# A change to a kernel

A Trainium2 kernel in Tile. Each change is traced through the code before it is run; then its result is given, and at the end why.

## The reference

~~~python
import numpy as np
import jax
import jax.numpy as jnp
def _softmax(x, axis=-1):
    return jax.nn.softmax(x, axis=axis)
def _gelu(x):
    return jax.nn.gelu(x, approximate=True)
def _silu(x):
    return jax.nn.silu(x)
def _sigmoid(x):
    return jax.nn.sigmoid(x)
def _layernorm(x, axis=-1, eps=1e-05):
    m = jnp.mean(x, axis=axis, keepdims=True)
    v = jnp.var(x, axis=axis, keepdims=True)
    return (x - m) / jnp.sqrt(v + eps)
def _scatter_add(tgt, idx, src, axis=0):
    return tgt.at[idx].add(src)
def _segment_sum(src, seg, n):
    return jax.ops.segment_sum(src, seg, n)
kernel_name = 'mk_gnn_preln_d2_gnn_r8_21e7b8'
def setup_inputs(seed: int=0):
    np.random.seed(seed)
    _w = jnp.asarray
    def _rec_inputs():
        import jax
        import jax.numpy as jnp
        _gk = jax.random.key(seed)
        x = -0.0002117 + 1 * jax.random.normal(jax.random.fold_in(_gk, 1), (12500, 256), jnp.float32)
        src = jax.random.randint(jax.random.fold_in(_gk, 2), (200000,), 0, 12500, jnp.int32)
        dst = jnp.minimum((12500 * jax.random.uniform(jax.random.fold_in(_gk, 3), (200000,)) ** 2.0).astype(jnp.int32), 99999)
        _o = jnp.argsort(dst, stable=True)
        src = src[_o]
        dst = dst[_o]
        edge_weight = jax.random.uniform(jax.random.fold_in(_gk, 13), (200000,), jnp.float32, 0.0, 1)
        edge_weight1 = jax.random.uniform(jax.random.fold_in(_gk, 14), (200000, 1), jnp.float32, 0.0, 1)
        return (x, src, dst, edge_weight, edge_weight1)
    x, src, dst, edge_weight, edge_weight1 = _rec_inputs()
    def _L0_gnn_setup():
        import jax, jax.numpy as jnp
        import numpy as np
        N_NODES = 12500
        N_EDGES = 400000
        IN_DIM = 256
        OUT_DIM = 256
        key = jax.random.key(seed)
        k1, k2, k3, k4, k5 = jax.random.split(key, 5)
        x = jax.random.normal(k1, (N_NODES, IN_DIM), dtype=jnp.float32)
        limit = np.sqrt(6.0 / (IN_DIM + OUT_DIM)).astype(np.float32)
        weight = jax.random.uniform(k2, (IN_DIM, OUT_DIM), dtype=jnp.float32, minval=-limit, maxval=limit)
        values = jax.random.uniform(k3, (N_EDGES,), dtype=jnp.float32)
        row = jnp.sort(jax.random.randint(k4, (N_EDGES,), 0, N_NODES, dtype=jnp.int32))
        col = jax.random.randint(k5, (N_EDGES,), 0, N_NODES, dtype=jnp.int32)
        return {'x': x, 'weight': weight, 'values': values, 'row': row, 'col': col}
    _L0_gnn_all = _L0_gnn_setup()
    _L0_gnn_in = {k: v for k, v in _L0_gnn_all.items() if k in ('weight',)}
    del _L0_gnn_all
    def _L1_gnn_setup():
        import jax, jax.numpy as jnp
        import numpy as np
        BS = 512
        EMBED = 256
        NHEAD = 8
        HDIM = EMBED // NHEAD
        E = BS * BS
        def _xavier(key, shape):
            lim = float(np.sqrt(6.0 / (shape[0] + shape[1])))
            return jax.random.uniform(key, shape, jnp.float32, -lim, lim)
        key = jax.random.key(seed)
        ks = jax.random.split(key, 6)
        feats = jax.random.normal(ks[0], (BS, EMBED), jnp.float32)
        dst = jnp.repeat(jnp.arange(BS), BS)
        src = jnp.tile(jnp.arange(BS), BS)
        edge_index = jnp.stack([src, dst], axis=1).astype(jnp.int32)
        edge_attr = jnp.zeros((E, 1), jnp.float32)
        return {'feats': feats, 'edge_index': edge_index, 'edge_attr': edge_attr, 'Wq': _xavier(ks[1], (EMBED, EMBED)), 'bq': jnp.zeros((EMBED,), jnp.float32), 'Wk': _xavier(ks[2], (EMBED, EMBED)), 'bk': jnp.zeros((EMBED,), jnp.float32), 'Wv': _xavier(ks[3], (EMBED, EMBED)), 'bv': jnp.zeros((EMBED,), jnp.float32), 'Wo': _xavier(ks[4], (EMBED, EMBED)), 'bo': jnp.zeros((EMBED,), jnp.float32)}
    _L1_gnn_all = _L1_gnn_setup()
    _L1_gnn_in = {k: v for k, v in _L1_gnn_all.items() if k in ('Wq', 'bq', 'Wk', 'bk', 'Wv', 'bv', 'Wo', 'bo')}
    del _L1_gnn_all
    return {'x': x, 'src': src, 'dst': dst, 'edge_weight': edge_weight, 'edge_weight1': edge_weight1, 'L0_gnn_weight': _L0_gnn_in['weight'], 'L1_gnn_Wq': _L1_gnn_in['Wq'], 'L1_gnn_bq': _L1_gnn_in['bq'], 'L1_gnn_Wk': _L1_gnn_in['Wk'], 'L1_gnn_bk': _L1_gnn_in['bk'], 'L1_gnn_Wv': _L1_gnn_in['Wv'], 'L1_gnn_bv': _L1_gnn_in['bv'], 'L1_gnn_Wo': _L1_gnn_in['Wo'], 'L1_gnn_bo': _L1_gnn_in['bo']}
def reference(x, src, dst, edge_weight, edge_weight1, L0_gnn_weight, L1_gnn_Wq, L1_gnn_bq, L1_gnn_Wk, L1_gnn_bk, L1_gnn_Wv, L1_gnn_bv, L1_gnn_Wo, L1_gnn_bo):
    import jax
    import jax.numpy as jnp
    def _L0_gnn_ref(x, weight, values, row, col):
        import jax, jax.numpy as jnp
        import numpy as np
        N_NODES = 12500
        N_EDGES = 400000
        IN_DIM = 256
        OUT_DIM = 256
        h = x @ weight
        msgs = values[:, None] * h[col]
        out = jax.ops.segment_sum(msgs, row, num_segments=N_NODES)
        return out
    def _L1_gnn_ref(feats, edge_index, edge_attr, Wq, bq, Wk, bk, Wv, bv, Wo, bo):
        import jax, jax.numpy as jnp
        import numpy as np
        BS = 512
        EMBED = 256
        NHEAD = 8
        HDIM = EMBED // NHEAD
        E = BS * BS
        def _xavier(key, shape):
            lim = float(np.sqrt(6.0 / (shape[0] + shape[1])))
            return jax.random.uniform(key, shape, jnp.float32, -lim, lim)
        bs = feats.shape[0]
        scale = 1.0 / np.sqrt(HDIM)
        q = (feats @ Wq.T + bq).reshape(bs, NHEAD, HDIM).transpose(1, 0, 2)
        k = (feats @ Wk.T + bk).reshape(bs, NHEAD, HDIM).transpose(1, 0, 2)
        v = (feats @ Wv.T + bv).reshape(bs, NHEAD, HDIM).transpose(1, 0, 2)
        r, c = (edge_index[:, 0], edge_index[:, 1])
        qe = q[:, c, :]
        ke = k[:, r, :]
        ve = v[:, r, :]
        sim = jnp.einsum('hed,hed->eh', qe, ke) * scale
        m = jax.ops.segment_max(sim, c, num_segments=bs)
        p = jnp.exp(sim - m[c])
        s = jax.ops.segment_sum(p, c, num_segments=bs)
        attn = p / s[c]
        out_e = attn.T[..., None] * ve
        out_e = out_e.transpose(1, 0, 2).reshape(-1, NHEAD * HDIM)
        agg = jax.ops.segment_sum(out_e, c, num_segments=bs)
        return agg @ Wo.T + bo
    edge_index_t = jnp.stack([src, dst], axis=1)
    h = jnp.maximum(_layernorm(x, axis=-1), 0.0)
    x = x + _L0_gnn_ref(h, L0_gnn_weight, edge_weight, src, dst)
    h = jnp.maximum(_layernorm(x, axis=-1), 0.0)
    x = x + _L1_gnn_ref(h, edge_index_t, edge_weight1, L1_gnn_Wq, L1_gnn_bq, L1_gnn_Wk, L1_gnn_bk, L1_gnn_Wv, L1_gnn_bv, L1_gnn_Wo, L1_gnn_bo)
    return x
_drawn_inputs = setup_inputs
def setup_inputs(seed=0):
    import zlib
    import numpy as np
    out = dict(_drawn_inputs(seed))
    spreads = {'L1_gnn_bq': (0.0, 2.0),
     'L1_gnn_bk': (0.0, 2.0),
     'L1_gnn_bv': (0.0, 0.316),
     'L1_gnn_bo': (0.0, 0.316)}
    factors = {'L1_gnn_Wq': 8.0, 'L1_gnn_Wk': 8.0}
    for name, (base, spread) in spreads.items():
        noise = np.random.default_rng([zlib.crc32(name.encode()), seed]).standard_normal(out[name].shape)
        drawn = base * np.exp(spread * noise) if base else spread * noise
        out[name] = jnp.asarray(drawn.astype(out[name].dtype))
    for name, factor in factors.items():
        out[name] = (out[name] * factor).astype(out[name].dtype)
    return out
~~~

## The kernel

This version passes the check below. Parts that the changes do not touch are left out, as marked.

~~~python
from contextlib import ExitStack
import concourse.bass as bass
from concourse import mybir
from concourse.masks import make_identity
F32 = mybir.dt.float32
I32 = mybir.dt.int32
U8 = mybir.dt.uint8
I16 = mybir.dt.int16
ALU = mybir.AluOpType
AF = mybir.ActivationFunctionType
AX = mybir.AxisListType
PSUM = bass.MemoryType.PSUM
DRAM = bass.MemoryType.DRAM
N, E, D, H, DH = 12500, 200000, 256, 8, 32
P = 128
G = 512
W = G // P
# ... lines 18 to 20 left out
NPT = 3
NS = NPT * P
NB = 8
LAG = NB + 3
PRE = 3
ZC = 20
PRE0 = 4
HC = 4
# ... lines 29 to 32 left out
NJ, CB, CJ = 98, 2, 7
NR0 = P * NJ
# ... lines 35 to 39 left out
SW = 125
SCALE = float(DH) ** -0.5
def blk(g):
    return g // P, g % P
class Gnn:
    def __init__(self, tc, ins, out):
        self.tc, self.nc, self.i, self.out = tc, tc.nc, ins, out
    def consts(self, cp):
        nc = self.nc
        self.ident = cp.tile([P, P], F32, name="ident")
# ... lines 50 to 61 left out
        nc.vector.tensor_scalar(self.trash, self.pcol, float(N), None, op0=ALU.add)
# ... lines 63 to 72 left out
    def sort_consts(self, it, ic):
        nc, kp = self.nc, self.k0
# ... lines 75 to 81 left out
        self.turn = kp.tile([P, 7, P], F32, name="turn")
# ... lines 83 to 103 left out
        pc = self.tp.tile([P, G], F32, name="tps", bufs=2).rearrange("p (w e) -> p w e", e=P)
# ... lines 105 to 108 left out
    def prep_a(self, b):
        nc, cp, wp = self.nc, self.kp, self.wp
# ... lines 111 to 117 left out
        if b < NPT:
# ... lines 119 to 122 left out
            K = wp.tile([P, G], F32, name="K")
# ... lines 124 to 151 left out
    def sort(self, b):
        nc, wp, tp = self.nc, self.wp, self.tp
        K, V = self.KW
# ... lines 155 to 160 left out
        def stage(d, flip=False, kp=None, vp=None):
# ... lines 162 to 164 left out
            if kp is None:
                kp = tp.tile([P, G], F32, name="kp", bufs=1)[:, :G // 2].rearrange("p (n m) -> p n m", m=d)
                nc.scalar.copy(kp, c)
            else:
                kp = halves(kp, d, flip)[1]
# ... lines 170 to 174 left out
            K = wp.tile([P, G], F32, name="K")
# ... lines 176 to 182 left out
        def turned(t):
            ps = tp.tile([P, G], F32, name="tps", bufs=2)
            for w in range(W):
                nc.tensor.transpose(ps[:, w * P:(w + 1) * P], t[:, w * P:(w + 1) * P], self.ident)
            return ps
# ... lines 188 to 193 left out
        for k in range(10, 17):
            kt, vt = turned(K), turned(V)
            K = wp.tile([P, G], F32, name="K")
            nc.vector.tensor_tensor(K.rearrange("p (w e) -> p w e", e=P), kt.rearrange("p (w e) -> p w e", e=P),
                                    self.turn[:, k - 10][:, None, :].to_broadcast([P, W, P]), op=ALU.mult)
            V = wp.tile([P, G], F32, name="W")
# ... lines 200 to 206 left out
            K = wp.tile([P, G], F32, name="K")
            nc.scalar.copy(K, kt)
            V = wp.tile([P, G], F32, name="W")
# ... lines 210 to 232 left out
        br = tp.tile([P, G], F32, name="tps", bufs=2)[:, :P]
# ... lines 234 to 252 left out
        self.part[b] = dT, eT, sT, gs, cs
    def layernorm_relu(self, xt, h, r=P):
        mv = self.ln_stats(xt, r)
        sd = self.ln_root(mv, r)
        self.ln_scale(sd, mv, r)
        self.ln_norm(xt, h, sd, r)
    def ln_stats(self, xt, r):
        nc, wp = self.nc, self.wp
        st = wp.tile([P, 6], F32, name="st")
        nc.vector.bn_stats(st[:r], xt[:r])
        mv = wp.tile([P, 2], F32, name="mv", bufs=5)
        nc.vector.bn_aggr(mv[:r], st[:r])
        return mv
    def ln_root(self, mv, r):
        sd = self.wp.tile([P, 2], F32, name="sd", bufs=5)
        self.nc.scalar.activation(sd[:r, 0:1], mv[:r, 1:2], AF.Sqrt, bias=self.eps[:r])
        return sd
    def ln_scale(self, sd, mv, r):
        nc = self.nc
        nc.vector.reciprocal(sd[:r, 0:1], sd[:r, 0:1])
        nc.vector.scalar_tensor_tensor(sd[:r, 1:2], mv[:r, 0:1], -1.0, sd[:r, 0:1], op0=ALU.mult, op1=ALU.mult)
    def ln_norm(self, xt, h, sd, r):
        self.nc.scalar.activation(h[:r], xt[:r], AF.Relu, bias=sd[:r, 1:2], scale=sd[:r, 0:1])
    def load_l0(self, g):
        nc, wp = self.nc, self.wp
        b, p = blk(g)
        v = nc.sync.value_load(self.gi[b][p:p + 1, 0:1], min_val=0, max_val=N - P)
        xt = wp.tile([P, D], F32, name="xt")
        nc.sync.dma_start(xt, self.i["x"][bass.ds(v, P), :])
        sr = wp.tile([P, W, P], I16, name="sr")
        nc.sync.dma_start(sr.rearrange("p w e -> p (w e)"),
                          bass.AP(tensor=self.SR.tensor, offset=self.SR.offset + p * G, ap=[[0, P], [1, G]]))
        self.ld[g] = xt, sr
    def bank(self):
        return self.tp.tile([P, G], F32, name="pg", bufs=2)
    def group_l0(self, g):
        nc, wp = self.nc, self.wp
        p = blk(g)[1]
        xt, sr = self.ld.pop(g)
        h = wp.tile([P, D], F32, name="h", bufs=3)
        self.layernorm_relu(xt, h)
        pt = self.tp.tile([P, 2, P], F32, name="pt", bufs=1)
        for k in range(2):
            nc.tensor.transpose(pt[:, k], h[:, k * P:(k + 1) * P], self.ident)
        ht = wp.tile([P, 2, P], F32, name="ht", bufs=3)
        nc.scalar.copy(ht, pt)
        ph = self.bank()[:, :D]
        for k in range(2):
            nc.tensor.matmul(ph, ht[:, k], self.w0[:, k], start=(k == 0), stop=(k == 1))
        hw = wp.tile([P, D], F32, name="hw")
        nc.scalar.copy(hw, ph)
# ... lines 304 to 309 left out
        for w in range(W):
            nc.vector.tensor_scalar(oh[:, w], self.iop, self.cl0[:, p, w:w + 1], self.cew[:, p, w:w + 1],
                                    op0=ALU.is_equal, op1=ALU.mult)
            nc.vector.scalar_tensor_tensor(scr, S[:, w], 1.0, self.lower, op0=ALU.mult, op1=ALU.mult,
                                           accum_out=cnt[:, w:w + 1])
        tr = wp.tile([P, W], F32, name="tr", bufs=1)
        nc.vector.tensor_scalar(tr, cnt, 0.0, self.trash, op0=ALU.is_gt, op1=ALU.mult)
# ... lines 317 to 323 left out
        nc.scalar.copy(ct, pct)
        ms = wp.tile([P, W, D], F32, name="ms")
        for a in range(W // 2):
            pm = self.bank().rearrange("p (c d) -> p c d", d=D)
            for c in range(2):
                nc.tensor.matmul(pm[:, c], ct[:, 2 * a + c], hw, start=True, stop=True)
            nc.scalar.copy(ms[:, 2 * a:2 * a + 2], pm)
        for w in range(W):
            nc.gpsimd.indirect_dma_start(
                out=self.A[0], out_offset=bass.IndirectOffsetOnAxis(ap=idx[:, w:w + 1], axis=0),
                in_=ms[:, w], in_offset=None, compute_op=ALU.add)
        yield
    def hidden(self):
        nc, wp, tp = self.nc, self.wp, self.tp
        nt = (N + P - 1) // P
        X, Y, T = {}, {}, {}
        def rows(t, c):
            n = min(HC * P, N - c * HC * P) // P
            return t[c * HC * P:(c * HC + n) * P].rearrange("(k p) d -> p k d", p=P), n
        def load(c):
            X[c] = wp.tile([P, HC, D], F32, name="xh", bufs=3)
            v, n = rows(self.i["x"], c)
            nc.sync.dma_start(X[c][:, :n], v)
            if N - (c * HC + n) * P < P and n < HC:
                nc.sync.dma_start(X[c][:N % P, n], self.i["x"][N - N % P:N])
        def tile_of(i):
            return divmod(i, HC) + (min(P, N - i * P),)
        def stats(i):
            c, j, r = tile_of(i)
            if j == 0 and (c + 2) * HC < nt:
                load(c + 2)
            T[i] = {"mv": self.ln_stats(X[c][:, j], r)}
        def root(i):
            r = tile_of(i)[2]
            T[i]["sd"] = self.ln_root(T[i]["mv"], r)
        def scale(i):
            self.ln_scale(T[i]["sd"], T[i]["mv"], tile_of(i)[2])
        def norm(i):
            c, j, r = tile_of(i)
            h = T[i]["h"] = wp.tile([P, D], F32, name="h", bufs=3)
            self.ln_norm(X[c][:, j], h, T[i]["sd"], r)
        def turn(i):
            r = tile_of(i)[2]
            pt = T[i]["pt"] = tp.tile([P, 2, P], F32, name="pt", bufs=1)
            for k in range(2):
                nc.tensor.transpose(pt[:, k, :r], T[i]["h"][:r, k * P:(k + 1) * P], self.ident[:r, :r])
        def turned(i):
            r = tile_of(i)[2]
            ht = T[i]["ht"] = wp.tile([P, 2, P], F32, name="ht", bufs=3)
            nc.scalar.copy(ht[:, :, :r], T[i]["pt"][:, :, :r])
        def mult(i):
            r = tile_of(i)[2]
            ph = T[i]["ph"] = self.bank()[:, :D]
            for k in range(2):
                nc.tensor.matmul(ph[:r], T[i]["ht"][:, k, :r], self.w0[:, k], start=(k == 0), stop=(k == 1))
        def put(i):
            c, j, r = tile_of(i)
            if j == 0:
                Y[c] = wp.tile([P, HC, D], F32, name="yh")
            nc.scalar.copy(Y[c][:r, j], T.pop(i)["ph"][:r])
            if j == HC - 1 or i == nt - 1:
                v, n = rows(self.HW, c)
                nc.sync.dma_start(v, Y[c][:, :n])
                if r < P:
                    nc.sync.dma_start(self.HW[N - r:N], Y[c][:r, n])
        load(0)
        load(1)
        fs = ((turn, 4), (mult, 5), (stats, 0), (scale, 2), (root, 1), (norm, 3), (turned, 4), (put, 5))
# ... lines 392 to 396 left out
    def load_s(self, g):
        nc = self.nc
        b, p = blk(g)
        hg = self.hg[g] = self.wp.tile([P, W, D], F32, name="hg", bufs=PRE0 + 2)
        for w in range(W):
            nc.gpsimd.indirect_dma_start(out=hg[:, w], out_offset=None, in_=self.HW,
                                         in_offset=bass.IndirectOffsetOnAxis(ap=self.part[b][0][:, w * P + p:w * P + p + 1],
                                                                             axis=0))
    def onehot_s(self, g):
        b, p = blk(g)
        _, eT, sT, _, _ = self.part[b]
        oh = self.ohs[g] = self.wp.tile([P, W, P], F32, name="ohs")
        for w in range(W):
            c = slice(w * P + p, w * P + p + 1)
            self.nc.vector.tensor_scalar(oh[:, w], self.iop, sT[:, c], eT[:, c], op0=ALU.is_equal, op1=ALU.mult)
    def sum_s(self, g):
        nc = self.nc
        b, p = blk(g)
        oh, hg = self.ohs.pop(g), self.hg.pop(g)
        pg = self.pgs[g] = self.bank()[:, :D]
        for w in range(W):
            if p and w == W - 1:
                nc.tensor.matmul(pg[0:1], self.part[b][4][:, p:p + 1], self.wn[g - 1], start=False, stop=False)
            nc.tensor.matmul(pg, oh[:, w], hg[:, w], start=(w == 0), stop=(w == W - 1))
        self.wn.pop(g - 1, None)
# ... lines 422 to 428 stand in the diff
            wn = self.wn[g] = self.wp.tile([P, D], F32, name="wn")
# ... lines 430 to 438 stand in the diff
        xv = self.i["x"].rearrange("n d -> (n d)").rearrange("(p f) -> p f", p=P)
        n = N * D // P // ZC
        for j in range(ZC):
            s = slice(j * n, (j + 1) * n)
            yield lambda s=s: eng.dma_start(tv[:, s], xv[:, s])
    def zero_agg(self, z, eng):
        w = D + H
        q, m = divmod(N + P, P)
        nz = z.shape[1] // w
# ... lines 448 to 452 left out
    def prep_b(self):
        nc, cp, wp = self.nc, self.kp, self.wp
        self.wt = {}
        for n in ("q", "k", "v", "o"):
# ... lines 457 to 459 left out
            for k in range(2):
                for a in range(2):
                    nc.tensor.transpose(pw[:, k, a * P:(a + 1) * P], raw[:, a, k * P:(k + 1) * P], self.ident)
            self.wt[n] = pw
            if n in "kv":
                if n == "k":
                    self.wkv = self.wk.tile([P, 2, 2 * D], F32, name="wkv", bufs=1)
                o = self.wkv[:, :, (n == "v") * D:(n == "v") * D + D]
            else:
                t = (cp if n == "o" else self.wk).tile([P, 2, D], F32, name="wt" + n, bufs=1)
                self.wt[n] = t
                o = t
            nc.scalar.copy(o, pw)
        self.bias = self.wk.tile([P, 3, D], F32, name="bias", bufs=1)
        self.bo = cp.tile([P, D], F32, name="bo")
        for k, n in enumerate(("k", "v", "q", "o")):
            v = self.i["L1_gnn_b" + n]
            nc.sync.dma_start(self.bias[:, k] if n != "o" else self.bo, bass.AP(tensor=v.tensor, offset=v.offset, ap=[[0, P], [1, D]]))
    def rows(self, t, c, n):
        return t[:NR0].rearrange("(p j) d -> p j d", p=P)[:, c * n:(c + 1) * n]
    def project(self):
        nc, wp, tp = self.nc, self.wp, self.tp
        X, KV, Q, HT = {}, {}, {}, {}
        def head(i):
            c, j = divmod(i, CB)
            if j == 0:
                X[c] = wp.tile([P, CB, D], F32, name="x1", bufs=4)
                nc.sync.dma_start(X[c], self.rows(self.A[NPT], c, CB))
                KV[c] = wp.tile([P, CB, 2 * D], F32, name="kvo")
                Q[c] = wp.tile([P, CB, D], F32, name="qo")
            h = wp.tile([P, D], F32, name="h", bufs=4)
            self.layernorm_relu(X[c][:, j], h)
            pt = tp.tile([P, 2, P], F32, name="pt", bufs=2)
            for k in range(2):
                nc.tensor.transpose(pt[:, k], h[:, k * P:(k + 1) * P], self.ident)
            ht = HT[i] = wp.tile([P, 2, P], F32, name="ht", bufs=3)
            nc.scalar.copy(ht, pt)
        def tail(i):
            c, j = divmod(i, CB)
            ht = HT.pop(i)
            pkv = tp.tile([P, 2 * D], F32, name="pkv", bufs=2)
            pq = tp.tile([P, D], F32, name="pq", bufs=2)
            for k in range(2):
                nc.tensor.matmul(pkv, ht[:, k], self.wkv[:, k], start=(k == 0), stop=(k == 1))
            for k in range(2):
                nc.tensor.matmul(pq, ht[:, k], self.wt["q"][:, k], start=(k == 0), stop=(k == 1))
            nc.vector.tensor_add(KV[c][:, j], pkv, self.bias[:, 0:2].rearrange("p a d -> p (a d)"))
            nc.vector.tensor_add(Q[c][:, j], pq, self.bias[:, 2])
            if j == CB - 1:
                nc.scalar.dma_start(self.rows(self.KV, c, CB), KV.pop(c))
                nc.sync.dma_start(self.rows(self.Q, c, CB), Q.pop(c))
        with self.tc.manual_schedule(engines={mybir.EngineType.PE}):
            for i in range(NJ + 1):
                if i < NJ:
                    head(i)
                if i > 0:
                    tail(i - 1)
    def load_prev_rows(self, t, v, b):
# ... lines 518 to 525 left out
        else:
# ... lines 527 to 530 left out
            nc.sync.dma_start(t[r:r + 1, TAIL + 1:, None],
                              bass.AP(tensor=v.tensor, offset=v.offset + E - 1,
                                      ap=[[1, 1], [0, G - TAIL - 1], [1, 1]]))
    def prep_s(self, b):
        nc, wp = self.nc, self.wp
        ng = min(P, NG - b * P)
        df, gb = self.df[b], self.gb[b]
        base, last = gb[:, 1:2], gb[:, 2:3]
        pi = wp.tile([P, G], I32, name="pi", bufs=1)
        self.load_prev_rows(pi, self.i["dst"], b)
        pf = wp.tile([P, G], F32, name="pf", bufs=1)
        nc.vector.tensor_copy(pf, pi)
        sl = wp.tile([P, G], F32, name="sl", bufs=1)
        nc.vector.tensor_scalar(sl, df, base, None, op0=ALU.subtract)
        bad = wp.tile([P, G], F32, name="bad", bufs=1)
        nc.vector.tensor_scalar(bad, sl, float(QW - 1), None, op0=ALU.is_gt)
        nc.vector.tensor_scalar(sl, sl, 0.0, 255.0, op0=ALU.max, op1=ALU.min)
        su = wp.tile([P, G], U8, name="su", bufs=1)
        nc.vector.tensor_copy(su, sl)
        nc.sync.dma_start(self.SL[b * P:b * P + ng], su[:ng])
        top = wp.tile([P, 1], F32, name="top")
        nc.vector.tensor_sub(top, last, base)
        ne = wp.tile([P, 1], F32, name="ne")
        nc.vector.tensor_scalar(ne, top, 0.0, None, op0=ALU.not_equal)
        t = wp.tile([P, G], F32, name="t", bufs=1)
        nc.vector.tensor_scalar(t, sl, 0.0, float(QW), op0=ALU.is_equal, op1=ALU.mult)
        isl = wp.tile([P, G], F32, name="isl", bufs=1)
        nc.vector.tensor_scalar(isl, sl, top, ne, op0=ALU.is_equal, op1=ALU.mult)
        nc.vector.tensor_tensor(t, t, sl, op=ALU.max)
        nc.vector.scalar_tensor_tensor(sl, sl, float(QW + 1), isl, op0=ALU.subtract, op1=ALU.mult)
        nc.vector.tensor_sub(sl, sl, t)
        self.nsl[b] = self.kp.tile([P, P, W], F32, name=f"nsl{b}")
        self.cols(sl, ng, [self.nsl[b]])
        mk = wp.tile([P, G + 4], F32, name="mk", bufs=1)
        nc.vector.tensor_tensor(t, pf, df, op=ALU.not_equal)
        nc.vector.tensor_scalar(mk[:, :G], t, NEG, None, op0=ALU.mult)
        nc.vector.memset(mk[:, 0:1], NEG)
        nc.vector.memset(mk[:, G:], NEG)
        nc.sync.dma_start(self.MK[b * P:b * P + ng], mk[:ng])
        nc.sync.dma_start(self.PD[b * 2 * P:(b + 1) * 2 * P].rearrange("(p c) -> p c", c=2), gb[:, 1:3])
        nc.vector.tensor_tensor(t, pf, df, op=ALU.is_gt)
        nc.vector.tensor_tensor(bad, bad, t, op=ALU.max)
        nc.vector.tensor_reduce(self.fl[:, b, 1:2], bad, op=ALU.max, axis=AX.X)
        if b < NPT:
            return
        nc.vector.tensor_scalar(bad, self.l0r, float(P - 1), None, op0=ALU.is_gt)
        nc.vector.tensor_tensor(bad, bad, t, op=ALU.max)
        nc.vector.tensor_reduce(self.fl[:, b, 0:1], bad, op=ALU.max, axis=AX.X)
    def load_l1(self, g):
        nc, wp = self.nc, self.wp
        b, p = blk(g)
        i = g % SB
        if i == 0:
# ... lines 584 to 586 left out
            nc.sync.dma_start(sl[:, :ns].rearrange("p g e -> p (g e)"),
                              bass.AP(tensor=self.SL.tensor, offset=self.SL.offset + g * G, ap=[[0, QW], [1, ns * G]]))
            self.sb[g // SB] = qt, sl
        qt, sl = self.sb[g // SB]
        v = self.base[g] = nc.sync.value_load(self.gi[b][p:p + 1, 1:2], min_val=0, max_val=N - 1)
        nc.sync.dma_start(qt[:, i], self.Q[bass.ds(v, QW), :])
        kv = wp.tile([P, W, 2 * D], F32, name="kvt", bufs=LAG + PRE + 1)
        for w in range(W):
            nc.gpsimd.indirect_dma_start(out=kv[:, w], out_offset=None, in_=self.KV,
                                         in_offset=bass.IndirectOffsetOnAxis(ap=self.csi[b][:, p, w:w + 1], axis=0))
        self.ld[g] = qt[:, i], sl[:, i], kv
    def onehot_t(self, g):
        nc = self.nc
        oht = self.wp.tile([QW, W, P], F32, name="oht")
        sl = self.ld[g][1].rearrange("p (w e) -> p w e", w=W)
        nc.scalar.activation(oht, sl, AF.Abs, bias=self.npcol[:QW])
        nc.scalar.activation(oht, oht, AF.Relu, bias=1.0, scale=-1.0)
# ... lines 604 to 610 left out
        nc.scalar.activation(oh, oh, AF.Relu, bias=1.0, scale=-1.0)
        self.oh[g] = oh
    def similarity(self, g):
        nc, wp, tp = self.nc, self.wp, self.tp
        i = g % NB
        qt, _, kv = self.ld[g]
# ... lines 617 to 627 left out
    def softmax_steps(self, k):
        nc, wp, tp = self.nc, self.wp, self.tp
        nb = min(NB, NG - k * NB)
        R = nb * H
        T = {}
# ... lines 633 to 674 left out
    def weigh(self, g):
        kv, pv = self.ld.pop(g)[2], self.pv[g]
# ... lines 677 to 679 left out
    def aggregate(self, g):
        nc, wp, tp = self.nc, self.wp, self.tp
# ... lines 682 to 700 left out
        self.ld, self.sim, self.pb, self.oht, self.oh, self.pv, self.pg = {}, {}, {}, {}, {}, {}, {}
        self.sb, self.base = {}, {}
# ... lines 703 to 736 left out
    def merge_steps(self):
        nc, wp, tp = self.nc, self.wp, self.tp
# ... lines 739 to 742 left out
        T = {}
# ... lines 744 to 747 left out
        def loads():
# ... lines 749 to 751 left out
            nc.sync.dma_start(pdr, bass.AP(tensor=pd.tensor, offset=pd.offset, ap=[[0, P], [1, KB * P]]))
            nc.sync.dma_start(pdc[:, :, None], bass.AP(tensor=pd.tensor, offset=pd.offset, ap=[[1, P], [P, KB], [1, 1]]))
            T.update(pdr=pdr, S=S, pdc=pdc)
        def same():
# ... lines 756 to 760 left out
            for k in range(KB):
                nc.vector.tensor_scalar(S[:, k], pdr[:, k * P:(k + 1) * P], pdc[:, k:k + 1], None, op0=ALU.is_equal)
                nc.vector.scalar_tensor_tensor(scr, S[:, k], 1.0, self.lower, op0=ALU.mult, op1=ALU.mult,
                                               accum_out=cnt[:, k:k + 1])
            nc.vector.tensor_scalar(tr, cnt, 0.0, self.trash, op0=ALU.is_gt, op1=ALU.mult)
# ... lines 766 to 771 left out
            nc.vector.tensor_scalar(mk[:, 1:NR], mk[:, 1:NR], NEG, None, op0=ALU.mult)
# ... lines 773 to 777 left out
        def factors():
# ... lines 779 to 784 left out
            nc.scalar.activation(m, f, AF.Exp, scale=SCALE)
        def factor_cols():
            pf = T["pf"] = tp.tile([P, G], F32, name="ps", bufs=1)[:, :KB * H].rearrange("p (k h) -> p k h", h=H)
            fc = T["fc"] = wp.tile([P, KB, H], F32, name="fc", bufs=1)
            for k in range(KB):
                r = size(k)
                nc.tensor.transpose(pf[:r, k], T["m"][:, k * P:k * P + r], self.ident[:H, :H])
            nc.scalar.copy(fc[:, :KF], pf[:, :KF])
            if KF < KB:
                nc.scalar.copy(fc[:size(KF), KF], pf[:size(KF), KF])
# ... lines 795 to 797 left out
        def block(k):
            r, rt, fc = size(k), T["rt"], T["fc"]
            sc = wp.tile([P, D + H], F32, name="scm", bufs=2)
            nc.vector.tensor_tensor(sc[:r, :D].rearrange("p (h d) -> p h d", h=H),
                                    rt[:r, k, :D].rearrange("p (h d) -> p h d", h=H),
                                    fc[:r, k, :, None].to_broadcast([r, H, DH]), op=ALU.mult)
            nc.vector.tensor_mul(sc[:r, D:], rt[:r, k, D:], fc[:r, k])
            pg = tp.tile([P, D + H], F32, name="pg", bufs=2)
# ... lines 806 to 809 left out
            nc.scalar.copy(ms[:r], pg[:r])
            nc.gpsimd.indirect_dma_start(
                out=self.AG, out_offset=bass.IndirectOffsetOnAxis(ap=T["idx"][:r, k:k + 1], axis=0),
# ... lines 813 to 817 left out
    def output(self):
        nc, wp, tp = self.nc, self.wp, self.tp
        X, AN, O, AT = {}, {}, {}, {}
        def head(i):
            c, j = divmod(i, CJ)
            if j == 0:
                a = wp.tile([P, CJ, D + H], F32, name="ac")
                nc.sync.dma_start(a, self.rows(self.AG, c, CJ))
                X[c] = wp.tile([P, CJ, D], F32, name="xc")
                nc.scalar.dma_start(X[c], self.rows(self.A[NPT], c, CJ))
                nc.gpsimd.tensor_add(X[c], X[c], self.bo[:, None, :].to_broadcast([P, CJ, D]))
# ... lines 829 to 832 left out
                nc.vector.tensor_tensor(AN[c].rearrange("p j (h d) -> p j h d", h=H),
                                        a[:, :, :D].rearrange("p j (h d) -> p j h d", h=H),
                                        s[:, :, :, None].to_broadcast([P, CJ, H, DH]), op=ALU.mult)
                O[c] = wp.tile([P, CJ, D], F32, name="o")
            pt = tp.tile([P, 2, P], F32, name="ptc", bufs=2)
            for k in range(2):
                nc.tensor.transpose(pt[:, k], AN[c][:, j, k * P:(k + 1) * P], self.ident)
            at = AT[i] = wp.tile([P, 2, P], F32, name="at")
            nc.scalar.copy(at, pt)
        def tail(i):
            c, j = divmod(i, CJ)
            at = AT.pop(i)
            po = tp.tile([P, D], F32, name="poc", bufs=3)
            for k in range(2):
                nc.tensor.matmul(po, at[:, k], self.wt["o"][:, k], start=(k == 0), stop=(k == 1))
            nc.vector.tensor_add(O[c][:, j], po, X[c][:, j])
            if j == CJ - 1:
                self.store_rows(c, O.pop(c))
# ... lines 851 to 866 left out
    def flags(self):
        nc, wp = self.nc, self.wp
        r = wp.tile([P, 2], F32, name="flr")
        nc.vector.tensor_reduce(r, self.fl.rearrange("p b c -> p c b"), op=ALU.max, axis=AX.X)
        pt = self.tp.tile([P, 2, P], F32, name="pt", bufs=1)[:2, 0]
        nc.tensor.transpose(pt, r, self.ident)
        m = wp.tile([2, 1], F32, name="flm")
        nc.vector.tensor_reduce(m, pt, op=ALU.max, axis=AX.X)
        self.fi = self.kp.tile([2, 1], I32, name="fi")
        nc.vector.tensor_copy(self.fi, m)
    def flag(self, k):
        return self.nc.values_load(self.fi[k:k + 1, 0:1], min_val=0, max_val=1)
    def edge_cols(self, i, names):
        nc, wp = self.nc, self.wp
        out = []
        for n, v, dt in names:
            t = wp.tile([SW, 1], dt, name="e" + n, bufs=1)
            nc.sync.dma_start(t, v[bass.ds(i * SW, SW)][:, None])
            out.append(t)
        return out
    def gather(self, name, tab, idx, width):
        t = self.wp.tile([SW, width], F32, name=name, bufs=1)
        self.nc.gpsimd.indirect_dma_start(out=t, out_offset=None, in_=tab,
                                          in_offset=bass.IndirectOffsetOnAxis(ap=idx[:, 0:1], axis=0))
        return t
    def row_of(self, col):
        pt = self.tp.tile([SW, SW], F32, name="prow", bufs=1)
        self.nc.tensor.transpose(pt, col.to_broadcast([SW, SW]), self.ident[:SW, :SW])
        return pt
    def same(self, idx):
        nc, wp = self.nc, self.wp
# ... lines 898 to 903 left out
        nc.vector.scalar_tensor_tensor(scr, S, 1.0, self.lower[:SW, :SW], op0=ALU.mult, op1=ALU.mult, accum_out=cnt)
        nc.vector.tensor_scalar(cnt, cnt, 0.0, self.trash[:SW], op0=ALU.is_gt, op1=ALU.mult)
        first = wp.tile([SW, 1], I32, name="sfirst", bufs=1)
        nc.vector.tensor_tensor(first, cnt, f, op=ALU.max)
        return S, first
    def add_rows(self, tab, S, first, val, width):
        nc = self.nc
        ps = self.tp.tile([SW, width], F32, name="padd", bufs=1)
        nc.tensor.matmul(ps, S, val, start=True, stop=True)
        t = self.wp.tile([SW, width], F32, name="sadd", bufs=1)
        nc.scalar.copy(t, ps)
        nc.gpsimd.indirect_dma_start(out=tab, out_offset=bass.IndirectOffsetOnAxis(ap=first[:, 0:1], axis=0),
# ... lines 916 to 922 stand in the diff
            with tc.For_i(0, E // SW, 1) as i:
                si, di, ew = self.edge_cols(i, (("s", I["src"], I32), ("d", I["dst"], I32), ("w", I["edge_weight"], F32)))
                msg = self.gather("sx", self.HW, di, D)
                nc.vector.tensor_scalar(msg, msg, ew, None, op0=ALU.mult)
                S, first = self.same(si)
                self.add_rows(self.A[NPT], S, first, msg, D)
    def rest_l1(self):
        tc, nc, I = self.tc, self.nc, self.i
        with tc.If(self.flag(1) > 0), tc.tile_pool(name="ws", bufs=1) as self.wp, \
                tc.tile_pool(name="ps", bufs=1, space=PSUM) as self.tp:
# ... lines 933 to 937 left out
            z = wp.tile([P, (N + P + P - 1) // P * H], F32, name="zm")
            nc.vector.memset(z, NEG)
            nm = (N + P) // P
            nc.sync.dma_start(self.MT[:nm * P].rearrange("(p j) d -> p (j d)", p=P), z[:, :nm * H])
            nc.sync.dma_start(self.MT[nm * P:], z[:N + P - nm * P, :H])
            with tc.For_i(0, E // SW, 1) as i:
                si, di = self.edge_cols(i, (("s", I["src"], I32), ("d", I["dst"], I32)))
                q = self.gather("sq", self.Q, di, D)
                kv = self.gather("skv", self.KV, si, 2 * D)
                old = self.gather("sm", self.MT, di, H)
                nc.vector.tensor_mul(q, q, kv[:, :D])
                sim = wp.tile([SW, H], F32, name="ssim")
                nc.vector.tensor_reduce(sim, q.rearrange("p (h d) -> p h d", h=H), op=ALU.add, axis=AX.X)
                nc.sync.dma_start(self.SS[bass.ds(i * SW, SW), :], sim)
                S, first = self.same(di)
                nc.vector.tensor_scalar(S, S, 1.0, -NEG, op0=ALU.subtract, op1=ALU.mult)
                new = wp.tile([SW, H], F32, name="snew")
                for hh in range(H):
                    t = wp.tile([SW, SW], F32, name="smx")
                    nc.vector.tensor_tensor(t, self.row_of(sim[:, hh:hh + 1]), S, op=ALU.add)
                    nc.vector.tensor_reduce(new[:, hh:hh + 1], t, op=ALU.max, axis=AX.X)
                nc.vector.tensor_tensor(new, new, old, op=ALU.max)
                nc.gpsimd.indirect_dma_start(out=self.MT, out_offset=bass.IndirectOffsetOnAxis(ap=first[:, 0:1], axis=0),
                                             in_=new, in_offset=None)
            with tc.For_i(0, E // SW, 1) as i:
                si, di = self.edge_cols(i, (("s", I["src"], I32), ("d", I["dst"], I32)))
                kv = self.gather("skv", self.KV, si, 2 * D)
                m = self.gather("sm", self.MT, di, H)
                sim = wp.tile([SW, H], F32, name="ssim")
                nc.sync.dma_start(sim, self.SS[bass.ds(i * SW, SW), :])
                nc.vector.tensor_sub(sim, sim, m)
                pv = wp.tile([SW, D + H], F32, name="spv")
                nc.scalar.activation(pv[:, D:], sim, AF.Exp, scale=SCALE)
                nc.vector.tensor_tensor(pv[:, :D].rearrange("p (h d) -> p h d", h=H),
                                        kv[:, D:].rearrange("p (h d) -> p h d", h=H),
                                        pv[:, D:][:, :, None].to_broadcast([SW, H, DH]), op=ALU.mult)
                S, first = self.same(di)
                self.add_rows(self.AG, S, first, pv, D + H)
    def layer0(self):
        tc, nc = self.tc, self.nc
        ET = mybir.EngineType
        with tc.tile_pool(name="k0", bufs=1) as self.k0, tc.tile_pool(name="w0", bufs=2) as self.wp, \
                tc.tile_pool(name="p0", bufs=1, space=PSUM) as self.tp:
            self.z = self.k0.tile([P, N * D // P // ZC], F32, name="z")
            nc.vector.memset(self.z, 0.0)
# ... lines 983 to 989 stand in the diff
            todo = {}
# ... lines 991 to 1000 stand in the diff
                        fill.pop(0)()
            with tc.manual_schedule(engines={ET.SP, ET.PE, ET.DVE, ET.Activation, ET.Pool}):
                self.prep_a(0)
                nc.sync.dma_start(self.w0, self.i["L0_gnn_weight"].rearrange("(k p) o -> p k o", p=P))
                fills(2)
                rest = [self.sort(0), self.hidden()]
                s, gs, live = 0, [], None
                while rest or live:
                    for f in list(rest):
                        if next(f, self) is self:
                            rest.remove(f)
                    if s == 3:
                        self.prep_a(NPT)
                        for g in range(NS, NS + 2):
                            self.load_l0(g)
                        gs = list(range(NS, NG))
                    if s > 10:
                        if live is None and gs:
                            g = gs.pop(0)
                            live = self.group_l0(g)
                        if live is not None and next(live, self) is self:
                            live = None
                            if gs and gs[0] + 1 < NG:
                                self.load_l0(gs[0] + 1)
                    if s > 0:
                        fills(2)
                    s += 1
                for g in range(PRE0):
                    self.load_s(g)
                self.onehot_s(0)
# ... lines 1031 to 1037 stand in the diff
                        job = self.sort(b + 1)
                    if t < NS:
                        if t + PRE0 < NS:
# ... lines 1041 to 1047 stand in the diff
                        while quota >= 1.0:
                            quota -= 1.0
                            if next(job, self) is self:
                                job, quota = None, 0.0
# ... lines 1052 to 1064 stand in the diff
                        fill2.pop(0)()
                assert job is None and not fill and not fill2
    def run(self, hook=lambda k, n: None):
        tc, nc = self.tc, self.nc
        SP = mybir.EngineType.SP
        self.df, self.gb, self.gi, self.csi, self.nsl = {}, {}, {}, {}, {}
        with ExitStack() as es:
# ... lines 1072 to 1078 stand in the diff
            self.SL = self.dp.tile([NG, G], U8, name="SL")
            self.MK = self.dp.tile([NG, G + 4], F32, name="MK")
            self.PD = self.dp.tile([NBLK * 2 * P], F32, name="PD")
            self.PR = self.dp.tile([2 * NG, D + H], F32, name="PR")
            self.MT = self.dp.tile([N + P, H], F32, name="MT")
            self.SS = self.dp.tile([E, H], F32, name="SS")
            self.AG = self.dp.tile([N + P, D + H], F32, name="AG")
            self.fl = cp.tile([P, NBLK, 2], F32, name="fl")
            self.pm = cp.tile([H, NBT * NB * 2], F32, name="pm")
# ... lines 1088 to 1098 stand in the diff
                                                 mybir.EngineType.Activation, mybir.EngineType.Pool}):
                    self.layer1()
            hook(self, "l1")
            self.rest_l1()
            hook(self, "m")
            with tc.tile_pool(name="w3", bufs=3) as self.wp, tc.tile_pool(name="p3", bufs=1, space=PSUM) as self.tp:
                self.output()
def gnn_kernel(tc, x, src, dst, edge_weight, edge_weight1, L0_gnn_weight, L1_gnn_Wq, L1_gnn_bq, L1_gnn_Wk,
               L1_gnn_bk, L1_gnn_Wv, L1_gnn_bv, L1_gnn_Wo, L1_gnn_bo, out):
# ... lines 1108 to 1111 left out
def kernel(**inputs):
# ... lines 1113 to 1122 left out
    args["out"] = nc.dram_tensor("out_0", (N, D), F32, kind="ExternalOutput").ap()
# ... lines 1124 to 1127 left out
~~~

## The check

Each version is built for the chip and then run in the instruction-level simulator with its race detector on. The run must end, and the outputs must be finite and agree with the reference within bounds. A version can fail by a data race, a semaphore race, a deadlock, NaN or inf, wrong values, a read of memory that it has not written, or a refusal by the build. The simulator fills memory that was never written with NaN and refuses most reads of bytes that still belong to an earlier tile. Tile gives a tile its slot at its first write; tiles of one tag take their slots in the order in which the code first writes them, while other ready work may be reordered; a deadlock over slots is found when the kernel is built. The race detector takes semaphore waits and drains, with what follows from them, as order. Queue order serves between TensorE's matmuls and transposes, except in the row-tile case below; on another engine it does not order a compute instruction's write after an earlier compute instruction's read, whatever the distance. It also counts as data races, when nothing orders them, two engines on one PSUM bank and 32-partition quadrant, reads included; two matmuls from different row tiles of one tiling mode into one bank and quadrant; and two Pool instructions in which different Q7 cores both read or both write the same 16 partitions, the cores being counted from each operand's start partition. A wait on an engine's compute instruction covers its earlier compute instructions. Most reads of SBUF or PSUM bytes last written under another tensor's name are refused, padding included.

## Change 1, to the kernel above

~~~diff
--- before.py
+++ after.py
@@ -422,7 +422,7 @@
     def window_s(self, g):
         b, p = blk(g)
         v = self.base[g] = self.nc.sync.value_load(self.part[b][3][p:p + 1, 0:1], min_val=0, max_val=N - 1)
-        tw = self.tw[g] = self.wp.tile([P, D], F32, name="tw", bufs=5)
+        tw = self.tw[g] = self.wp.tile([P, D], F32, name="tw", bufs=4)
         self.nc.sync.dma_start(tw, self.A[b][bass.ds(v, P), :])
     def carry_s(self, g):
         if g % P < P - 1:
@@ -430,9 +430,48 @@
             self.nc.scalar.copy(wn, self.pgs[g])
     def store_s(self, g):
         nc = self.nc
-        ws = self.wp.tile([P, D], F32, name="ws", bufs=3)
+        ws = self.wp.tile([P, D], F32, name="ws", bufs=4)
         nc.vector.tensor_add(ws, self.pgs.pop(g), self.tw.pop(g))
-        nc.sync.dma_start(self.A[1 + blk(g)[0]][bass.ds(self.base.pop(g), P), :], ws)
+        v = self.base.pop(g)
+        nc.sync.dma_start(self.A[1 + blk(g)[0]][bass.ds(v, P), :], ws)
+        if blk(g)[0] == NPT - 1:
+            self.X[g] = dict(x=ws, base=v)
+    def project_s(self, t):
+        nc, wp, tp, X = self.nc, self.wp, self.tp, self.X
+        def turn(X):
+            X["pt"] = tp.tile([P, 2, P], F32, name="pt", bufs=1)
+            for k in range(2):
+                nc.tensor.transpose(X["pt"][:, k], X["h"][:, k * P:(k + 1) * P], self.ident)
+        def mult(X):
+            X["kv"] = tp.tile([P, G], F32, name="tps", bufs=2)
+            X["q"] = tp.tile([P, G], F32, name="kp", bufs=1)[:, :D]
+            for k in range(2):
+                nc.tensor.matmul(X["kv"], X["ht"][:, k], self.wkv[:, k], start=(k == 0), stop=(k == 1))
+            for k in range(2):
+                nc.tensor.matmul(X["q"], X["ht"][:, k], self.wt["q"][:, k], start=(k == 0), stop=(k == 1))
+        def stats(X):
+            X["mv"] = self.ln_stats(X["x"], P)
+        def root(X):
+            X["sd"] = self.ln_root(X["mv"], P)
+        def scale(X):
+            self.ln_scale(X["sd"], X["mv"], P)
+        def norm(X):
+            X["h"] = wp.tile([P, D], F32, name="h", bufs=3)
+            self.ln_norm(X["x"], X["h"], X["sd"], P)
+        def turned(X):
+            X["ht"] = wp.tile([P, 2, P], F32, name="ht", bufs=3)
+            nc.scalar.copy(X["ht"], X["pt"])
+        def put(X):
+            kv = wp.tile([P, G], F32, name="K")
+            nc.vector.tensor_add(kv, X["kv"], self.bias[:, 0:2].rearrange("p a d -> p (a d)"))
+            q = wp.tile([P, D], F32, name="hw")
+            nc.vector.tensor_add(q, X["q"], self.bias[:, 2])
+            nc.sync.dma_start(self.KV[bass.ds(X["base"], P), :], kv)
+            nc.sync.dma_start(self.Q[bass.ds(X["base"], P), :], q)
+        for f, k in ((turn, 3), (mult, 4), (stats, 0), (root, 0), (scale, 1), (norm, 2), (turned, 3), (put, 4)):
+            if t - 1 - k in X:
+                f(X[t - 1 - k])
+        X.pop(t - 5, None)
     def init_table(self, k, eng):
         nc = self.nc
         tv = self.A[k][:N].rearrange("n d -> (n d)").rearrange("(p f) -> p f", p=P)
@@ -916,7 +955,7 @@
                                      in_=t, in_offset=None, compute_op=ALU.add)
     def rest_l0(self):
         tc, nc, I = self.tc, self.nc, self.i
-        with tc.If(self.flag(0) > 0), tc.tile_pool(name="ws", bufs=1) as self.wp, \
+        with tc.tile_pool(name="ws", bufs=1) as self.wp, \
                 tc.tile_pool(name="ps", bufs=1, space=PSUM) as self.tp:
             for f in self.init_table(NPT, nc.sync):
                 f()
@@ -983,7 +1022,7 @@
             self.zrow = self.z[:, :D]
             self.consts(self.kp)
             self.w0 = self.k0.tile([P, 2, D], F32, name="w0")
-            self.ld, self.part, self.hg, self.ohs, self.pgs, self.wn, self.tw, self.base = [{} for _ in range(8)]
+            self.ld, self.part, self.hg, self.ohs, self.pgs, self.wn, self.tw, self.base, self.X = [{} for _ in range(9)]
             fill = list(self.init_table(0, nc.sync)) + [
                 lambda k=k: nc.sync.dma_start(self.A[k][N:], self.zrow) for k in range(NPT + 1)]
             fill2 = list(self.zero_agg(self.z[:, :D + H], nc.sync))
@@ -991,10 +1030,11 @@
             def at(t, *fs):
                 todo.setdefault(t, []).extend(fs)
             for b in range(NBLK):
-                at(262 + 10 * b, lambda b=b: self.prep_s(b))
-            at(310, self.flags)
-            at(320, self.prep_b)
-            at(330, lambda: nc.sync.dma_start(self.Q[NR0:], self.zrow[:N + P - NR0]))
+                at(162 + 20 * b, lambda b=b: self.prep_s(b))
+            at(140, lambda: nc.sync.dma_start(self.Q[N:], self.zrow))
+            at(141, lambda: nc.sync.dma_start(self.KV[N:], self.z[:, :2 * D]))
+            at(248, self.prep_b)
+            at(300, self.flags)
             def fills(n):
                 for _ in range(n):
                     if fill:
@@ -1031,7 +1071,7 @@
                 for g in range(2):
                     self.window_s(g)
                 job, quota = None, 0.0
-                for t in range(NS + 1):
+                for t in range(NS + 6):
                     b, p = blk(t)
                     if p == 2 and b + 1 < NPT:
                         self.prep_a(b + 1)
@@ -1041,7 +1081,7 @@
                             self.load_s(t + PRE0)
                         if t + 1 < NS:
                             self.onehot_s(t + 1)
-                    if t > 0:
+                    if 0 < t <= NS:
                         self.carry_s(t - 1)
                     if job is not None and p > 3:
                         quota += 1.14
@@ -1052,13 +1092,14 @@
                                 break
                     if t < NS and p >= 1 and t + 2 < (b + 1) * P:
                         self.window_s(t + 2)
-                    if t > 0:
+                    if 0 < t <= NS:
                         self.store_s(t - 1)
                     if t < NS and p == 0:
                         for g in range(t if b else 2, t + 3):
                             self.window_s(g)
                     if t < NS:
                         self.sum_s(t)
+                    self.project_s(t)
                     for f in todo.get(t, []):
                         f()
                     if t >= 130 and t % 2 == 0 and fill2:
@@ -1072,7 +1113,7 @@
             cp = es.enter_context(tc.tile_pool(name="c", bufs=1))
             self.dp = es.enter_context(tc.tile_pool(name="dram", bufs=1, space=DRAM))
             self.kp = cp
-            self.KV = self.dp.tile([NR0, 2 * D], F32, name="KV")
+            self.KV = self.dp.tile([N + P, 2 * D], F32, name="KV")
             self.Q = self.dp.tile([N + P, D], F32, name="Q")
             self.SR = self.dp.tile([NG - NS, G], I16, name="SR")
             self.HW = self.dp.tile([N, D], F32, name="HW")
@@ -1088,11 +1129,12 @@
             self.A = [self.dp.tile([N + P, D], F32, name=f"acc{k}") for k in range(NPT + 1)]
             with tc.tile_pool(name="wk", bufs=1) as self.wk:
                 self.layer0()
-                self.rest_l0()
                 hook(self, "l0")
-                with tc.tile_pool(name="wB", bufs=2) as self.wp, \
-                        tc.tile_pool(name="pB", bufs=1, space=PSUM) as self.tp:
-                    self.project()
+                with tc.If(self.flag(0) > 0):
+                    self.rest_l0()
+                    with tc.tile_pool(name="wB", bufs=2) as self.wp, \
+                            tc.tile_pool(name="pB", bufs=1, space=PSUM) as self.tp:
+                        self.project()
             hook(self, "b")
             with tc.tile_pool(name="w1", bufs=2) as self.wp, tc.tile_pool(name="p1", bufs=1, space=PSUM) as self.tp:
                 with tc.manual_schedule(engines={SP, mybir.EngineType.PE, mybir.EngineType.DVE,
~~~

### Trace

1. The hunks in order.
 - `tw` goes from 5 to 4 buffers and `ws` from 3 to 4, both `[P, D]`.
 - `store_s` keeps `ws` and the base value in `self.X[g]` for the last block.
 - `project_s` is new. It uses PSUM tags `pt`, `tps`, `kp`, SBUF tags `st`, `mv`, `sd`, `h`, `ht`, `K`, `hw`, and writes DRAM `KV` and `Q`.
 - `rest_l0` loses its `tc.If`, and `self.X` is initialised.
 - `prep_s` moves to t = 162 + 20b, `prep_b` to 248 and `flags` to 300. Zero fills of `Q[N:]` and `KV[N:]` come at 140 and 141.
 - The loop runs to NS + 5, with `0 < t <= NS` guards on `carry_s` and `store_s`.
 - `KV` grows to N + P rows.
 - `run` puts `rest_l0` and `project` under one `tc.If`.

2. Do four `tw` slots suffice?
 - At t=1, `self.window_s(t + 2)` takes group 3 while 0, 1 and 2 are held: four live tiles. `store_s(0)` follows.
 - At t=2, group 4 needs group 0's slot, whose reader `store_s(0)` was issued at t=1.
 - At t=256, p is 0, so `window_s(t + 2)` is skipped. `store_s(255)` runs first, then groups 256, 257 and 258 are taken.
 - At t=381, `t + 2 < (b + 1) * P` is 383 < 384, so 383 is the last window.
 The live count never exceeds four, and each reuse waits on an instruction already issued.

3. Does `ws` live long enough? Group 256 is stored at t=257, and its `stats` (k=0) come after that. `norm` reads `X["x"]` when t-1-2 = 256, so at t=259. The slot is wanted again by group 260 at t=261. The last reader is well before that writer, and the store DMA was issued at 257.

4. The pipeline for g=256, in the printed order turn, mult, stats, root, scale, norm, turned, put:
 - t=257: stats, root; t=258: scale; t=259: norm writes `h`.
 - t=260: turn, then turned.
 - t=261: mult, then put; then `X.pop(256)`.
 Turn at 260 reads `h` from 259, and mult at 261 reads `ht` from 260. With five buffers, `mv` spans two trips and `sd` three. `h` and `ht` have three buffers and span two trips. The last group, 383, gets turn at 387 and put at 388; the loop ends at t=389. No consumer precedes its producer in issue order, so the fixed engine order contains no cycle here.

5. PSUM slots. `pt` (one buffer) is written by turn and read by turned in the same trip. `flags` at 300 runs after `project_s(300)`, so its transpose waits only on an earlier copy. `tps` and `kp` are written by mult and read by put in one trip. The sort that also uses them is started only for `b + 1 < NPT`, and its last run must deliver `part[2]` before t=256, ahead of the first mult at 261. `X["kv"]` is 512 fp32, exactly one 2 KiB bank, and q is 256 columns in its own bank. No tag or bank is added. Each pair of matmuls starts with `start=(k == 0)` and completes before another group opens in that bank, as the Trainium skill's PSUM page requires.

6. Could the moved `prep_s` and `prep_b` lock with the running sort? `prep_s(0..3)` runs at 162, 182, 202 and 222, while `sort(2)` is stepped from about t=132; `prep_b` runs at 248. `df` and `gb` for block 2 would have to come from `prep_a(2)` at t=130, before 202. `prep_s` calls `self.cols`, which may take a `tps` bank. A lock would need the sort to yield with both `tps` tiles unread. The printed lines consume `kt` directly after `turned`, but the yield points are left out. In the passing order `prep_a(NPT)` is itself placed between steps of `sort(0)`, although early. Nothing printed shows a lock; a residue of doubt remains.

7. `wkv`, `wt["q"]` and `bias` are written by `prep_b` at 248, before the first mult at 261. They live in pool `wk`, which encloses both `layer0` and the later `project`.

8. Is every row of `KV` and `Q` written? Project windows are exactly the windows stored into `A[NPT]`. `output` reads `A[NPT]` rows 0..NR0-1, and only these windows and the `A[k][N:]` fill write that table on the unflagged path. Hence rows below N are covered. `Q[N:]` and `KV[N:]` are filled with 128 rows. `z` has 12500·256/128/20 = 1250 columns, so `self.z[:, :2*D]` fits. A base of at most N-1 ends at N+127, inside N+P rows.

9. Are overlapping rows right? Window g also writes rows at or beyond the next base, holding partial sums. `A[NPT]` has the same overlap: the later window overwrites, and its row 0 includes the carry matmul on `pg[0:1]`. Puts are issued in g order into `KV` and `Q`. The Trainium skill's DMA page says queue order alone does not order two writes, so completion waits are needed. Both are Tile-tracked tiles written through `bass.ds`, so Tile adds those waits, and the `KV[N:]` fill at 141 is tracked likewise. The final content equals projection of the final row.

10. Numbers: rows past N are zero or a small sum. `ln_root` adds `eps`, so no division by zero arises. Bias slices `0:2` and `2` match the k, v, q order. Both adds in `put` take one PSUM and one SBUF input on the Vector engine, which is legal.

11. Base values stay in SP registers from `window_s` (two trips ahead) to put at g+5, about eight live. `load_l1` also retains base values in `self.base`. No limit in the code is shown to be passed.

12. The `tc.If`: `flags` at t=300 follows every `prep_s` and writes `fi` before `self.flag(0)`. Inside it `rest_l0` opens and closes its pools, then `run` opens `wB` and `pB` around `project`. A `manual_schedule` inside an If is new; whether the builder accepts it is not contradicted by any printed line. On the unflagged path `KV` and `Q` already hold the result, and on the flagged path `project` rewrites all NR0 rows after `A[NPT]` is rebuilt.

13. Loop tail: for t=384..389, b=3, so `b + 1 < NPT` is false, loads and sums are guarded by `t < NS`, and `store_s` stops at 384. SBUF for `tw` plus `ws` is unchanged at eight tiles.

14. Forecast: the riskiest access is the overlapping dynamic write into `KV` and `Q`, closed by Tile's tracking of `self.KV[bass.ds(X["base"], P), :]` in issue order. The remaining doubts are the interleaving of the moved preparation with the sort and the scheduled block inside the If. No fault is established, so a pass is expected.

Verdict before the run: it passes the check (chance of passing: 77 in 100).

### Result

The version passed the check. It also gave the right result on a Trainium2 chip.

## Why change 1 passed

A near version produced NaN or inf:

~~~text
NonfiniteError: Q_61 has 6656 nan elements, 27.083333333333332%
~~~

From that version to this one:

~~~diff
--- before.py
+++ after.py
@@ -1032,4 +1032,6 @@
             for b in range(NBLK):
                 at(162 + 20 * b, lambda b=b: self.prep_s(b))
+            at(140, lambda: nc.sync.dma_start(self.Q[N:], self.zrow))
+            at(141, lambda: nc.sync.dma_start(self.KV[N:], self.z[:, :2 * D]))
             at(248, self.prep_b)
             at(300, self.flags)
~~~

The change drops `self.Q[NR0:]` zeroing at t=330 and stops running `project`, which wrote rows 0 to 12543, unless the flag is set. `project_s` writes only P rows from each window's base, so rows past N are written only as far as the last windows happen to reach.

Layer 1 reads further: `nc.sync.dma_start(qt[:, i], self.Q[bass.ds(v, QW), :])`, with v as large as N-1. The line that keeps this right is `at(140, lambda: nc.sync.dma_start(self.Q[N:], self.zrow))`. It fills rows 12500 to 12627 before the first put at t=261.

The near version lacks it and its KV twin. Its message gives 6656 NaN of 24576 elements: 96 rows of 256, of which 26 were never written. The message names only `Q_61`; that the reader is the load above is likely, since it takes QW rows of 256. The deciding rule is the checker's: the simulator fills memory that was never written with NaN, so never-written rows of an F32 DRAM tensor such as `Q` read as NaN.

No run removed only the `KV[N:]` fill, so whether it is needed is not shown. In the kernel before the change, the `project` rows and the `Q[NR0:]` fill together covered every row of Q.

The trace in hindsight. The forecast was right. Step 8 decided it: it found 128 rows of `Q[N:]` filled and windows ending inside N+P. It never named the reader that runs past N, `load_l1`, and step 14 put the risk on overlapping writes instead, so the real hazard was closed only in passing.

Step 5 sets the deadline four trips too late, though its conclusion stands, in "must deliver `part[2]` before t=256": `self.load_s(t + PRE0)` reads it for group 256 at t=252. The other recounted numbers hold.

Step 6 rested on left-out yield points and step 12 on unknown builder behaviour. The pass settles both for this build: no slot deadlock and the schedule inside the If accepted.

To carry over. When a full-table producer is replaced by per-window writes, compare the furthest row that any later fixed-width load can reach with the rows the windows are sure to write, and find the line that fills the remainder before that load.
